# A change to a kernel

A Trainium2 kernel in Tile. Each change is traced through the code before it is run; then its result is given, and at the end why.

## The inputs

From the reference program:

~~~python
kernel_name = 'mk_recurrent_d1_jaxref_r2_63b9a3'
_drawn_inputs = setup_inputs
def setup_inputs(seed: int=0):
    np.random.seed(seed)
    _w = jnp.asarray
    def _L0_attn_setup():
        import jax, jax.numpy as jnp
        import numpy as np
        import math
        B, L, D, N = (8, 2048, 512, 16)
        key = jax.random.key(seed)
        k1, k2, k3, k4, k5, k6 = jax.random.split(key, 6)
        return {'x': jax.random.normal(k1, (B, L, D), dtype=jnp.float32), 'delta': jax.random.normal(k2, (D, N, 1), dtype=jnp.float32), 'alpha': jax.random.normal(k3, (D, N, 1), dtype=jnp.float32), 'beta': jax.random.normal(k4, (D, N, 1), dtype=jnp.float32), 'gamma': jax.random.normal(k5, (D, N), dtype=jnp.float32), 'omega': jax.random.normal(k6, (D,), dtype=jnp.float32)}
    _L0_attn_in = _L0_attn_setup()
    def _L0_ffn_setup():
        import jax, jax.numpy as jnp
        import numpy as np
        D_MODEL = 512
        NUM_EXPERTS = 8
        TOP_K = 2
        key = jax.random.key(seed)
        ks = jax.random.split(key, 5)
        scale = 1.0 / np.sqrt(D_MODEL)
        x = jax.random.normal(ks[0], (4, 1024, D_MODEL), dtype=jnp.float32)
        We = jax.random.uniform(ks[1], (NUM_EXPERTS, D_MODEL, D_MODEL), jnp.float32, -scale, scale)
        be = jax.random.uniform(ks[2], (NUM_EXPERTS, D_MODEL), jnp.float32, -scale, scale)
        Wg = jax.random.uniform(ks[3], (NUM_EXPERTS, D_MODEL), jnp.float32, -scale, scale)
        bg = jax.random.uniform(ks[4], (NUM_EXPERTS,), jnp.float32, -scale, scale)
        return {'x': x, 'We': We, 'be': be, 'Wg': Wg, 'bg': bg}
    _L0_ffn_in = _L0_ffn_setup()
    _d = {'L0_attn_x': _L0_attn_in['x'], 'L0_attn_delta': _L0_attn_in['delta'], 'L0_attn_alpha': _L0_attn_in['alpha'], 'L0_attn_beta': _L0_attn_in['beta'], 'L0_attn_gamma': _L0_attn_in['gamma'], 'L0_attn_omega': _L0_attn_in['omega'], 'L0_ffn_We': _L0_ffn_in['We'], 'L0_ffn_be': _L0_ffn_in['be'], 'L0_ffn_Wg': _L0_ffn_in['Wg'], 'L0_ffn_bg': _L0_ffn_in['bg']}
    _x0 = _d['L0_attn_x']
    _d['L0_attn_x'] = jax.random.normal(jax.random.fold_in(jax.random.key(seed), 1), (2, 4096, 512), dtype=_x0.dtype)
    del _x0
    return _d
def setup_inputs(seed=0):
    import zlib
    import numpy as np
    out = dict(_drawn_inputs(seed))
    spreads = {}
    factors = {'L0_ffn_be': 4.592}
    for name, (base, spread) in spreads.items():
        noise = np.random.default_rng([zlib.crc32(name.encode()), seed]).standard_normal(out[name].shape)
        drawn = base * np.exp(spread * noise) if base else spread * noise
        out[name] = jnp.asarray(drawn.astype(out[name].dtype))
    for name, factor in factors.items():
        out[name] = (out[name] * factor).astype(out[name].dtype)
    return out
~~~

## The kernel

This version passes the check below. Lines that stand in the diff are not repeated here, as marked.

~~~python
from contextlib import ExitStack
import concourse.bass as bass
import concourse.tile as tile
from concourse import mybir
from concourse.masks import make_identity
from concourse._compat import with_exitstack
FP = mybir.dt.float32
BF = mybir.dt.bfloat16
U32 = mybir.dt.uint32
I32 = mybir.dt.int32
AF = mybir.ActivationFunctionType
ALU = mybir.AluOpType
AX = mybir.AxisListType
# ... lines 14 to 21 stand in the diff
    tc: tile.TileContext,
    x: bass.AP,
    x_rev: bass.AP,
    params: bass.AP,
    omega: bass.AP,
    w_e: bass.AP,
    b_e: bass.AP,
    w_g: bass.AP,
    b_g: bass.AP,
    out: bass.AP,
    n_batch: int,
):
    nc = tc.nc
    C, _, D = x_rev.shape
    T = C * P
    NE = w_e.shape[0]
    KD = D // P
    N = params.shape[2] * P // D
    GD = P // N
    G = D // GD
    CB = C // n_batch
    NT = C + NE - 1
    QD = D // 4
    GQ = QD // GD
# ... lines 46 to 56 stand in the diff
    o_idx = [const.tile([P, NT], U32, name=f"o_idx{r}") for r in range(2)]
# ... lines 58 to 64 stand in the diff
        return ap.to_broadcast(list(shape))
    with ExitStack() as ab:
        abc = ab.enter_context(tc.tile_pool(name="ab_const", bufs=1))
        xn = big[:, 0:4, :].rearrange("p i (c d) -> p c i d", d=QD)
        xs = [big[:, i, :].rearrange("p (c d) -> p d c", d=QD) for i in range(4)]
        steps = abc.tile([P, P + 1], FP)
        carry = abc.tile([P, NP * n_batch, CB], FP)
        lnq = abc.tile([P, G], FP)
        q_chunk = abc.tile([P, G], FP)
        coef_p = abc.tile([P, G, NP], FP)
        stats = abc.tile([P, C, 4], FP)
# ... lines 76 to 82 stand in the diff
            steps, pattern=[[1, P + 1]], base=0, channel_multiplier=0,
            allow_small_or_imprecise_dtypes=True,
        )
        with ExitStack() as ph0:
            su = ph0.enter_context(tc.tile_pool(name="setup", bufs=1))
            xtp = ph0.enter_context(tc.tile_pool(name="xnT", bufs=2))
            ps_t = ph0.enter_context(tc.tile_pool(name="ps_t", bufs=3, space=PSUM))
            ps_k = ph0.enter_context(tc.tile_pool(name="ps_k", bufs=1, space=PSUM))
            ps_g = ph0.enter_context(tc.tile_pool(name="ps_g", bufs=2, space=PSUM))
            def late(i, n, m):
                return big[:, i, (C - n) * QD : (C - n) * QD + m]
            LC = 4
# ... lines 95 to 101 stand in the diff
            wg_sb = su.tile([P, KD, 32], FP)
            nc.gpsimd.memset(wg_sb, 0.0)
            nc.sync.dma_start(out=par, in_=params)
            nc.sync.dma_start(out=om, in_=omega)
            nc.sync.dma_start(out=wg_sb[:, :, 0:NE], in_=w_g)
            nc.sync.dma_start(out=gate_b, in_=b_g.to_broadcast([P, NE]))
            pa = su.tile([P, 2, G], FP)
            q = su.tile([P, G], FP)
            coef = su.tile([P, G], FP)
            nc.scalar.activation(pa, par[:, 0:2, :], AF.Sigmoid)
            nc.vector.tensor_mul(q, pa[:, 0, :], pa[:, 1, :])
            nc.vector.tensor_scalar(q, q, -1.0, 1.0, ALU.mult, ALU.add)
            nc.scalar.activation(lnq, q, AF.Ln)
            nc.vector.tensor_mul(coef, pa[:, 0, :], par[:, 2, :])
            nc.vector.scalar_tensor_tensor(
                coef, par[:, 3, :], float(N) ** -0.5, coef, ALU.mult, ALU.mult
            )
            own = su.tile([P, GD], FP)
            nc.gpsimd.memset(own, 1.0)
            nc.gpsimd.affine_select(
                out=own, in_=own, compare_op=ALU.is_ge, fill=0.0,
                base=0, pattern=[[-N, GD]], channel_multiplier=1,
            )
            nc.gpsimd.affine_select(
                out=own, in_=own, compare_op=ALU.is_ge, fill=0.0,
                base=N - 1, pattern=[[N, GD]], channel_multiplier=-1,
            )
            nc.gpsimd.memset(coef_w, 0.0)
            for a in range(NR):
                nc.gpsimd.tensor_tensor(
                    coef_w.rearrange("p (b a) j -> p a b j", a=NR)[:, a, :, a * GD : (a + 1) * GD],
                    bc(own.unsqueeze(1), P, G // NR, GD),
                    bc(coef.rearrange("p (b a) -> p a b", a=NR)[:, a, :].unsqueeze(2), P, G // NR, GD),
                    ALU.mult,
                )
            nc.gpsimd.memset(kp, 0.0)
            k_ps = ps_k.tile([P, KD, P], FP)
            for dt in range(KD):
                for h in range(2):
                    ex = ex_b[h].rearrange("p (j a t) -> p j a t", j=NR, a=2)
                    rates = lnq.rearrange("p (k j a) -> p k j a", k=KD, j=NR)[
                        :, dt, :, 2 * h : 2 * h + 2
                    ]
                    nc.gpsimd.tensor_tensor(
                        ex, bc(steps[:, 0:P].unsqueeze(1).unsqueeze(1), P, NR, 2, P),
                        bc(rates.unsqueeze(3), P, NR, 2, P), ALU.mult,
                    )
                    flat = ex.rearrange("p j a t -> p (j a t)")
                    nc.scalar.activation(flat, flat, AF.Exp)
                    for a in range(2):
                        for j in range(NR):
                            g = dt * 16 + j * 4 + 2 * h + a
                            nc.tensor.matmul(
                                k_ps[32 * j : 32 * j + 32, dt, :], coef_w[:, g, :], ex[:, j, a, :],
                                start=h == 0 and a == 0, stop=h == 1 and a == 1,
                            )
            nc.vector.tensor_copy(kp[:, :, P - 1 : 2 * P - 1], k_ps)
            nc.vector.tensor_add(kp[:, :, P - 1], kp[:, :, P - 1], om)
            nc.sync.dma_start(out=k_dram.rearrange("(dt p) m -> p dt m", p=P), in_=kp)
            nc.scalar.activation(q_chunk, lnq, AF.Exp, scale=float(P))
            own_p = su.tile([P, NP], FP)
            nc.gpsimd.tensor_add(own_p, own[:, 0:NP], own[:, NP : 2 * NP])
            for i in range(2, NR):
                nc.gpsimd.tensor_add(own_p, own_p, own[:, i * NP : (i + 1) * NP])
            nc.gpsimd.tensor_tensor(
                coef_p, bc(own_p.unsqueeze(1), P, G, NP), bc(coef.unsqueeze(2), P, G, NP), ALU.mult
            )
            nc.gpsimd.memset(carry, 1.0)
            nc.gpsimd.memset(carry[:, :, 0:1], 0.0)
            nc.gpsimd.memset(flip, 0.0)
            nc.gpsimd.affine_select(
                out=flip, in_=flip, compare_op=ALU.not_equal, fill=1.0,
                base=1 - P, pattern=[[1, P]], channel_multiplier=1,
# ... lines 175 to 182 stand in the diff
                    nc.vector.bn_stats(st[:, i, :], xt[:, i, :])
                    nc.vector.bn_aggr(stats[:, c + i, 2:4], st[:, i, :])
                rstd = stats[:, c : c + LC, 3]
                nc.scalar.activation(rstd, rstd, AF.Sqrt, bias=eps)
                nc.vector.reciprocal(rstd, rstd)
                xnT = xnT_b[c // LC % 2].rearrange("p (k c t) -> p k c t", k=KD, c=LC)
                for i in range(LC):
                    engine = nc.gpsimd if i == LC - 1 else nc.vector
                    engine.tensor_scalar(
                        xn[:, c + i, :, :], xt[:, i, :].rearrange("p (i d) -> p i d", d=QD),
                        stats[:, c + i, 2:3], stats[:, c + i, 3:4], ALU.subtract, ALU.mult,
                    )
                    pt = ps_t.tile([P, KD, P], FP, tag="pt")
                    for k in range(KD):
                        nc.tensor.transpose(pt[:, k, :], xn[:, c + i, k, :], ident)
                    nc.scalar.copy(xnT[:, :, i, :], pt)
                lq = ps_g.tile([P, P], FP, tag="lq")
                for k in range(KD):
                    for i in range(LC):
                        nc.tensor.matmul(
                            lq[32 * i : 32 * i + 32, :], wg_sb[:, k, :], xnT[:, k, i, :],
                            start=k == 0, stop=k == KD - 1,
                        )
                lqs = xtp.tile([P, P], FP, tag="lqs")
                nc.scalar.copy(lqs, lq)
                lt = ps_t.tile([P, LC, 32], FP, tag="pt")
                nc.tensor.transpose(lt.rearrange("p c j -> p (c j)"), lqs, ident)
                nc.vector.tensor_add(
# ... lines 211 to 226 stand in the diff
        )
        nc.gpsimd.iota(
# ... lines 229 to 237 stand in the diff
        nc.gpsimd.memset(mask[:, :, 0:1], 0.0)
        nc.gpsimd.memset(ones, 1.0)
        nc.gpsimd.memset(tri, 1.0)
        nc.gpsimd.affine_select(
            out=tri, in_=tri, compare_op=ALU.is_gt, fill=0.0,
            base=0, pattern=[[1, P]], channel_multiplier=-1,
        )
        ohs = [rtile("oh0", None, BF), rtile("oh1", None, BF)]
        tmp = rtile("tmp")
# ... lines 247 to 353 stand in the diff
        def load_toep(g):
# ... lines 355 to 394 stand in the diff
                    P, NS * NP, n_batch, CB - 1,
# ... lines 396 to 411 stand in the diff
            return pys
        def outputs(u, i, pys, toep):
            g = u * NS + i
            for r in range(NR):
                for d in range(NP):
# ... lines 417 to 423 stand in the diff
                        )
# ... lines 425 to 495 stand in the diff
            spare[region] = at + n * width
# ... lines 497 to 519 stand in the diff
            for before in puts:
                tc.declare_no_dep(
                    put.ins, before.ins, reason="each token has one slot: other rows"
                )
            puts.append(put)
        held_e = {}
        def experts_of(r, j, engine):
            n = 4
            key = (r, j // n, engine)
            if key not in held_e:
                j0 = j // n * n
                j1 = min(j0 + n, NT)
                _, held_e[key] = nc.values_load_multi_w_load_instructions(
                    e_idx[r][0:1, j0:j1], engines=[engine], min_val=0, max_val=NE - 1,
                    skip_runtime_bounds_check_because="a count of NE - 1 comparisons",
                )
            return held_e[key][j % n]
        work_list = [(r, j) for r in range(2) for j in range(NT)]
        def x_of(i):
            r, j = work_list[i]
            if r == 1 and j < FIRST:
                return x_b[j]
            return yx_b[i % len(yx_b)][:, D : 2 * D]
        def fetch(i):
            r, j = work_list[i]
            if r == 0 or j < FIRST:
                gather(x_of(i), x, x_idx[r][:, j : j + 1])
            if r == 1:
                gather(sg_b[j % len(sg_b)], s_dram[:, :], x_idx[r][:, j : j + 1])
# ... lines 549 to 632 stand in the diff
):
    import numpy as np
    import concourse.bacc as bacc
    from concourse.bass_utils import run_bass_kernel_spmd
    x = np.asarray(L0_attn_x)
    B, L, D = x.shape
    N = np.asarray(L0_attn_gamma).shape[-1]
    NE = np.asarray(L0_ffn_We).shape[0]
    C, KD = B * L // P, D // P
    def by_state(a):
        return np.asarray(a).reshape(D * N // P, P).T
    arrays = {
        "x": x.reshape(C * P, D),
        "x_rev": x.reshape(C, P, D)[:, ::-1, :],
        "params": np.stack(
            [by_state(a) for a in (L0_attn_delta, L0_attn_alpha, L0_attn_beta, L0_attn_gamma)],
            axis=1,
        ),
        "omega": np.asarray(L0_attn_omega).reshape(KD, P).T,
        "w_e": np.asarray(L0_ffn_We).transpose(0, 2, 1),
        "b_e": np.asarray(L0_ffn_be).reshape(1, NE, D),
        "w_g": np.asarray(L0_ffn_Wg).T.reshape(KD, P, NE).transpose(1, 0, 2),
        "b_g": np.asarray(L0_ffn_bg).reshape(1, NE),
    }
    arrays = {f"in_{k}": np.ascontiguousarray(a) for k, a in arrays.items()}
    nc = bacc.Bacc("TRN2", target_bir_lowering=False, num_devices=1)
    args = [
        nc.dram_tensor(k, a.shape, mybir.dt.from_np(a.dtype), kind="ExternalInput").ap()
        for k, a in arrays.items()
    ]
    args.append(nc.dram_tensor("out_0", (C * P, D), FP, kind="ExternalOutput").ap())
    with tile.TileContext(nc) as tc:
        tile_ssm_then_moe(tc, *args, n_batch=B)
    r = run_bass_kernel_spmd(nc, [arrays], core_ids=[0])
    return r.results[0]["out_0"].reshape(B, L, D)
~~~

## The check

Each version is built for the chip and then run in the instruction-level simulator with its race detector on. The run must end, and the outputs must be finite and agree with the reference within bounds. A version can fail by a data race, a semaphore race, a deadlock, NaN or inf, wrong values, a read of memory that it has not written, or a refusal by the build. The simulator fills memory that was never written with NaN and refuses most reads of bytes that still belong to an earlier tile. Tile gives a tile its slot at its first write; tiles of one tag take their slots in the order in which the code first writes them, while other ready work may be reordered; a deadlock over slots is found when the kernel is built. The race detector takes semaphore waits and drains, with what follows from them, as order. Queue order serves between TensorE's matmuls and transposes, except in the row-tile case below; on another engine it does not order a compute instruction's write after an earlier compute instruction's read, whatever the distance. It also counts as data races, when nothing orders them, two engines on one PSUM bank and 32-partition quadrant, reads included; two matmuls from different row tiles of one tiling mode into one bank and quadrant; and two Pool instructions in which different Q7 cores both read or both write the same 16 partitions, the cores being counted from each operand's start partition. A wait on an engine's compute instruction covers its earlier compute instructions. Most reads of SBUF or PSUM bytes last written under another tensor's name are refused, padding included.

## Change 1, to the kernel above

~~~diff
--- before.py
+++ after.py
@@ -14,8 +14,30 @@
 P = 128
 EPS = 1e-5
 SX = 4
-AHEAD = 5
+AHEAD = 6
 NOWHERE = float(1 << 20)
+class InOrder:
+    def __init__(self, tc):
+        self.tc = tc
+        self.last = {}
+        self.info = mybir.DependencyInfo(
+            mybir.DependencyClass.NoSync, mybir.DependencyReason.SCHED_ONLY
+        )
+        for name in ("tensor", "vector", "scalar", "gpsimd", "sync"):
+            setattr(self, name, InOrderEngine(self, getattr(tc.nc, name)))
+    def follow(self, made):
+        before = self.last.get(made.ins.engine)
+        if before is not None:
+            self.tc.add_manual_dep(made.ins, before.name, self.info, reason="in order")
+        self.last[made.ins.engine] = made.ins
+        return made
+class InOrderEngine:
+    def __init__(self, order, engine):
+        self.order = order
+        self.engine = engine
+    def __getattr__(self, name):
+        make = getattr(self.engine, name)
+        return lambda *args, **kwargs: self.order.follow(make(*args, **kwargs))
 @with_exitstack
 def tile_ssm_then_moe(
     ctx: ExitStack,
@@ -46,11 +68,13 @@
     NR = 4
     NP = GD // NR
     NS = 4
+    TB = 4
     PSUM = bass.MemoryType.PSUM
     const = ctx.enter_context(tc.tile_pool(name="const", bufs=1))
     dram = ctx.enter_context(tc.tile_pool(name="dram", bufs=1, space=bass.MemoryType.DRAM))
     k_dram = dram.tile([D, 2 * P], FP)
     s_dram = dram.tile([T, D + SX], FP)
+    slot_dram = [dram.tile([NT * P, 1], FP, name=f"slot{r}") for r in range(2)]
     yx_dram = dram.tile([T, 2 * D], FP)
     ident = const.tile([P, P], FP)
     x_idx = [const.tile([P, NT], U32, name=f"x_idx{r}") for r in range(2)]
@@ -58,7 +82,8 @@
     e_idx = [const.tile([P, NT], I32, name=f"e_idx{r}") for r in range(2)]
     make_identity(nc, ident)
     eps = const.tile([P, 1], FP)
-    sm = const.tile([P, 4, 12], FP)
+    io = InOrder(tc)
+    sm = const.tile([P, 6, 12], FP)
     nc.gpsimd.memset(eps, EPS)
     big = const.tile([P, 5, QD * C], FP)
     def bc(ap, *shape):
@@ -76,7 +101,7 @@
         gate_b = abc.tile([P, NE], FP)
         flip = abc.tile([P, P], FP)
         logits = abc.tile([P, C, NE], FP)
-        ldk = ab.enter_context(tc.tile_pool(name="toep", bufs=3))
+        ldk = ab.enter_context(tc.tile_pool(name="toep", bufs=TB))
         state = ab.enter_context(tc.tile_pool(name="state", bufs=1))
         work = ab.enter_context(tc.tile_pool(name="ab_work", bufs=2))
         nc.gpsimd.iota(
@@ -95,7 +120,7 @@
             xt_b = [big[:, 4, i * LC * D : (i + 1) * LC * D] for i in range(3)]
             ex_b = [big[:, 4, (3 * LC + 2 * i) * D : (3 * LC + 2 * i + 2) * D] for i in range(2)]
             coef_w = late(0, 16, G * 32).rearrange("p (g j) -> p g j", j=32)
-            xnT_b = [su.tile([P, KD * LC * P], FP, name="xnT"), late(2, 16, KD * LC * P)]
+            xnT_b = [late(2, 16, KD * LC * P), late(3, 16, KD * LC * P)]
             kp = late(1, 8, KD * 2 * P).rearrange("p (k m) -> p k m", k=KD)
             par = su.tile([P, 4, G], FP)
             om = su.tile([P, KD], FP)
@@ -175,8 +200,8 @@
             )
             for c in range(0, C, LC):
                 if c == C - 24:
-                    xnT_b[1] = big[:, 4, 3 * LC * D : 4 * LC * D]
-                xt = xt_b[c // LC % 3].rearrange("p (c d) -> p c d", d=D)
+                    xt_b, xnT_b = xt_b[0:2], [xt_b[2], big[:, 4, 3 * LC * D : 4 * LC * D]]
+                xt = xt_b[c // LC % len(xt_b)].rearrange("p (c d) -> p c d", d=D)
                 nc.sync.dma_start(out=xt, in_=x_rev[c : c + LC].rearrange("c p d -> p c d"))
                 st = xtp.tile([P, LC, 6], FP, tag="st")
                 for i in range(LC):
@@ -211,16 +236,14 @@
                     logits[:, c : c + LC, :], lt[:, :, 0:NE], bc(gate_b.unsqueeze(1), P, LC, NE)
                 )
         rt = ab.enter_context(tc.tile_pool(name="route", bufs=1))
-        rt2 = ab.enter_context(tc.tile_pool(name="route2", bufs=2))
         def rtile(name, shape=None, dt=FP):
             return rt.tile(shape or [P, C, NE], dt, name=name)
         iota_e = rtile("iota_e", [P, NE])
-        iota_s = rtile("iota_s", [P, P], BF)
         iota_f = rtile("iota_f", [P, P])
         mask = rtile("mask", [P, NE, C], BF)
         tri = rtile("tri", [P, P], BF)
         ones = rtile("ones", [P, P], BF)
-        back = rtile("back", [P, 1])
+        token = rtile("token", [P, C])
         nc.gpsimd.iota(
             iota_e, pattern=[[1, NE]], base=-NE, channel_multiplier=0,
             allow_small_or_imprecise_dtypes=True,
@@ -229,9 +252,8 @@
             iota_f, pattern=[[1, P]], base=0, channel_multiplier=0,
             allow_small_or_imprecise_dtypes=True,
         )
-        nc.gpsimd.tensor_copy(iota_s, iota_f)
         nc.gpsimd.iota(
-            back, pattern=[[1, 1]], base=P - 1, channel_multiplier=-1,
+            token, pattern=[[P, C]], base=P - 1, channel_multiplier=-1,
             allow_small_or_imprecise_dtypes=True,
         )
         nc.gpsimd.memset(mask, 1.0)
@@ -247,107 +269,97 @@
         tmp2 = logits
         tops = [rtile("top0", [P, C]), rtile("top1", [P, C])]
         first = rtile("first", [P, C])
-        lo = [rtile(f"lo{r}", [P, C]) for r in range(2)]
-        hi = [rtile(f"hi{r}", [P, C]) for r in range(2)]
-        i32 = rtile("i32", [P, 2, C], I32)
+        slots = [rtile(f"slots{r}", [P, C], U32) for r in range(2)]
         te = rtile("te", [P, 5, NE])
         te_i = rtile("te_i", [P, NE], I32)
-        ef = rtile("ef", [P, 2, NT])
-        ts = rtile("ts", [P, 2, NT])
+        ef = rtile("ef", [P, NT])
+        by_slot = rtile("by_slot", [P, P])
+        nc.gpsimd.memset(ef, NOWHERE)
+        for r in range(2):
+            nc.sync.dma_start(out=slot_dram[r].rearrange("(p j) o -> p (j o)", j=NT), in_=ef)
         def top2():
             for r in range(2):
                 top, oh = tops[r], ohs[r]
-                nc.vector.tensor_reduce(top, logits, AX.X, ALU.max)
-                nc.vector.tensor_tensor(
+                io.vector.tensor_reduce(top, logits, AX.X, ALU.max)
+                io.vector.tensor_tensor(
                     oh, logits, bc(top.unsqueeze(2), P, C, NE), ALU.is_equal
                 )
-                nc.vector.scalar_tensor_tensor(
+                io.vector.scalar_tensor_tensor(
                     tmp, oh, -float(NE), bc(iota_e.unsqueeze(1), P, C, NE), ALU.mult, ALU.add
                 )
-                nc.vector.tensor_reduce(first, tmp, AX.X, ALU.min)
-                nc.vector.tensor_scalar(first, first, float(NE), None, ALU.add)
-                nc.vector.tensor_tensor(
+                io.vector.tensor_reduce(first, tmp, AX.X, ALU.min)
+                io.vector.tensor_scalar(first, first, float(NE), None, ALU.add)
+                io.vector.tensor_tensor(
                     oh, bc(iota_e.unsqueeze(1), P, C, NE), bc(first.unsqueeze(2), P, C, NE),
                     ALU.is_equal,
                 )
                 if r == 0:
-                    nc.vector.scalar_tensor_tensor(
+                    io.vector.scalar_tensor_tensor(
                         logits, oh, -3.0e38, logits, ALU.mult, ALU.add
                     )
-            nc.vector.tensor_sub(first, tops[0], tops[1])
-            nc.scalar.activation(stats[:, :, 0], first, AF.Sigmoid)
-            nc.scalar.activation(stats[:, :, 1], first, AF.Sigmoid, scale=-1.0)
-        def positions(r, ps_r):
-            oh = ohs[r]
-            flat = oh.rearrange("p c e -> p (c e)")
-            pre = ps_r.tile([P, C, NE], FP, tag="rt", name=f"pre{r}")
-            tot = ps_r.tile([P, C, NE], FP, tag="tot", name=f"tot{r}")
-            nc.tensor.matmul(tot.rearrange("p c e -> p (c e)"), ones, flat, start=True, stop=True)
-            nc.tensor.matmul(pre.rearrange("p c e -> p (c e)"), tri, flat, start=True, stop=True)
-            by_e = tmp.rearrange("p c e -> p (c e)").rearrange("p (e c) -> p e c", e=NE)
-            upto = tmp2.rearrange("p c e -> p (c e)").rearrange("p (e c) -> p e c", e=NE)
-            nc.vector.tensor_copy(by_e, tot.rearrange("p c e -> p e c"))
-            nc.vector.tensor_tensor_scan(
+            io.vector.tensor_sub(first, tops[0], tops[1])
+            io.scalar.activation(stats[:, :, 0], first, AF.Sigmoid)
+            io.scalar.activation(stats[:, :, 1], first, AF.Sigmoid, scale=-1.0)
+        by_e = tmp.rearrange("p c e -> p (c e)").rearrange("p (e c) -> p e c", e=NE)
+        upto = tmp2.rearrange("p c e -> p (c e)").rearrange("p (e c) -> p e c", e=NE)
+        def count(r):
+            tot = ps_r.tile([P, C, NE], FP, tag="rt", name=f"tot{r}")
+            io.tensor.matmul(
+                tot.rearrange("p c e -> p (c e)"), ones, ohs[r].rearrange("p c e -> p (c e)"),
+                start=True, stop=True,
+            )
+            io.vector.tensor_copy(by_e, tot.rearrange("p c e -> p e c"))
+            io.vector.tensor_tensor_scan(
                 upto.rearrange("p e c -> p (e c)"), mask.rearrange("p e c -> p (e c)"),
                 by_e.rearrange("p e c -> p (e c)"), 0.0, ALU.mult, ALU.add,
             )
             n_t, ends, starts, one = (te[:, i, :] for i in range(4))
-            nc.vector.tensor_scalar(te_i, upto[:, :, C - 1], float(P - 1), None, ALU.add)
-            nc.vector.tensor_scalar(te_i, te_i, 7, None, ALU.arith_shift_right)
-            nc.vector.tensor_copy(n_t, te_i)
-            nc.vector.memset(one, 1.0)
-            nc.vector.tensor_tensor_scan(ends, one, n_t, 0.0, ALU.mult, ALU.add)
-            nc.vector.tensor_sub(starts, ends, n_t)
-            nc.vector.tensor_scalar(starts, starts, float(P), None, ALU.mult)
-            nc.vector.memset(ef[:, 0, :], 0.0)
+            io.vector.tensor_scalar(te_i, upto[:, :, C - 1], float(P - 1), None, ALU.add)
+            io.vector.tensor_scalar(te_i, te_i, 7, None, ALU.arith_shift_right)
+            io.vector.tensor_copy(n_t, te_i)
+            io.vector.memset(one, 1.0)
+            io.vector.tensor_tensor_scan(ends, one, n_t, 0.0, ALU.mult, ALU.add)
+            io.vector.tensor_sub(starts, ends, n_t)
+            io.vector.tensor_scalar(starts, starts, float(P), None, ALU.mult)
+            io.vector.memset(ef, 0.0)
             for e in range(NE - 1):
-                nc.vector.scalar_tensor_tensor(
-                    ef[:, 0, :], iota_f[:, 0:NT], ends[:, e : e + 1], ef[:, 0, :],
-                    ALU.is_ge, ALU.add,
-                )
-            nc.vector.tensor_copy(e_idx[r], ef[:, 0, :])
-            nc.vector.tensor_sub(upto, upto, by_e)
-            nc.vector.tensor_add(upto, upto, bc(starts.unsqueeze(2), P, NE, C))
-            nc.vector.tensor_add(tmp, pre, upto.rearrange("p e c -> p c e"))
-            nc.vector.tensor_mul(tmp, tmp, oh)
-            nc.vector.tensor_reduce(first, tmp, AX.X, ALU.add)
-            nc.vector.tensor_copy(i32[:, 0, :], first)
-            nc.vector.tensor_scalar(i32[:, 1, :], i32[:, 0, :], 127, None, ALU.bitwise_and)
-            nc.vector.tensor_copy(lo[r], i32[:, 1, :])
-            nc.vector.tensor_scalar(i32[:, 1, :], i32[:, 0, :], 7, None, ALU.arith_shift_right)
-            nc.vector.tensor_copy(hi[r], i32[:, 1, :])
-        def table_step(r, c, tab):
-            at = rt2.tile([P, P], BF, tag="at")
-            nc.vector.tensor_scalar(at, iota_s, lo[r][:, c : c + 1], None, ALU.is_equal)
-            val = rt2.tile([P, 2, NT], BF, tag="val")
-            vals = [float(c + 1), back]
-            for f in range(2):
-                nc.vector.tensor_scalar(
-                    val[:, f, :], iota_s[:, 0:NT], hi[r][:, c : c + 1], vals[f],
-                    ALU.is_equal, ALU.mult,
-                )
-            nc.tensor.matmul(
-                tab.rearrange("p f j -> p (f j)"), at,
-                val.rearrange("p f j -> p (f j)"), start=c == 0, stop=c == C - 1,
-            )
-        def table_end(r, tab):
-            nc.vector.tensor_copy(ts, tab)
-            row, none = ef[:, 0, :], ef[:, 1, :]
-            nc.vector.scalar_tensor_tensor(
-                row, ts[:, 0, :], float(P), ts[:, 1, :], ALU.mult, ALU.add
-            )
-            nc.vector.tensor_scalar(
-                x_idx[r], row, float(-P), 0.0, ALU.add, ALU.max
-            )
-            nc.vector.tensor_scalar(
-                none, ts[:, 0, :], 0.0, NOWHERE + P, ALU.is_equal, ALU.mult
-            )
-            nc.vector.scalar_tensor_tensor(
-                o_idx[r], row, float(-P), none, ALU.add, ALU.add
-            )
+                io.vector.scalar_tensor_tensor(
+                    ef, iota_f[:, 0:NT], ends[:, e : e + 1], ef, ALU.is_ge, ALU.add
+                )
+            io.vector.tensor_copy(e_idx[r], ef)
+            io.vector.tensor_sub(upto, upto, by_e)
+            io.vector.tensor_add(upto, upto, bc(starts.unsqueeze(2), P, NE, C))
+        def place(r):
+            pre = ps_r.tile([P, C, NE], FP, tag="rt", name=f"pre{r}")
+            io.tensor.matmul(
+                pre.rearrange("p c e -> p (c e)"), tri, ohs[r].rearrange("p c e -> p (c e)"),
+                start=True, stop=True,
+            )
+            io.vector.tensor_add(tmp, pre, upto.rearrange("p e c -> p c e"))
+            io.vector.tensor_mul(tmp, tmp, ohs[r])
+            io.vector.tensor_reduce(first, tmp, AX.X, ALU.add)
+            io.vector.tensor_copy(slots[r], first)
+        kept = {0: [], 1: []}
+        def tell(r, c):
+            put = io.gpsimd.indirect_dma_start(
+                out=slot_dram[r][:, :],
+                out_offset=bass.IndirectOffsetOnAxis(ap=slots[r][:, c : c + 1], axis=0),
+                in_=token[:, c : c + 1], in_offset=None, bounds_check=NT * P - 1, oob_is_err=False,
+            )
+            for before in kept[r]:
+                tc.declare_no_dep(put.ins, before.ins, reason="each token has its own slot")
+            kept[r].append(put)
+        def read_slots(r):
+            io.gpsimd.dma_start(
+                out=by_slot[0:NT, :], in_=slot_dram[r].rearrange("(j p) o -> j (p o)", p=P)
+            )
+        def index(r):
+            ts = ps_r.tile([P, NT], FP, tag="rt", name=f"ts{r}")
+            io.tensor.transpose(ts, by_slot[0:NT, :], ident[0:NT, 0:NT])
+            io.vector.tensor_copy(o_idx[r], ts)
+            io.vector.tensor_scalar(x_idx[r], ts, float(T - 1), None, ALU.min)
         ps_w = ab.enter_context(tc.tile_pool(name="ps_w", bufs=1, space=PSUM))
-        ps_h = ab.enter_context(tc.tile_pool(name="ps_h", bufs=1, space=PSUM))
-        ps_y = ab.enter_context(tc.tile_pool(name="ps_y", bufs=NR, space=PSUM))
+        ps_y = ab.enter_context(tc.tile_pool(name="ps_y", bufs=NR + 2, space=PSUM))
         ps_r = ab.enter_context(tc.tile_pool(name="ps_r", bufs=1, space=PSUM))
         adds = state.tile([P, NS * NP, n_batch, CB], FP)
         nc.gpsimd.memset(adds[:, :, :, 0:1], 0.0)
@@ -355,40 +367,45 @@
             chans = slice(g * GD, (g + 1) * GD)
             toep = ldk.tile([P, GD, P], FP, tag="toep")
             src = k_dram[chans, 0:P]
-            nc.sync.dma_start(
+            io.sync.dma_start(
                 out=toep,
                 in_=bass.AP(src.tensor, src.offset, [[1, P], [2 * P, GD], [1, P]]),
             )
             return toep
-        def states(u):
+        def powers_of(u):
             gs = slice(u * NS, (u + 1) * NS)
             powers = work.tile([P, NS, P + 1], FP, tag="powers")
-            nc.gpsimd.tensor_tensor(
+            io.gpsimd.tensor_tensor(
                 powers, bc(steps.unsqueeze(1), P, NS, P + 1),
                 bc(lnq[:, gs].unsqueeze(2), P, NS, P + 1), ALU.mult,
             )
-            nc.scalar.activation(powers, powers, AF.Exp)
+            io.scalar.activation(powers, powers, AF.Exp)
             decay = work.tile([P, NS, NP * C], FP, tag="decay", bufs=1)
-            nc.gpsimd.tensor_tensor(
+            io.gpsimd.tensor_tensor(
                 decay, bc(carry.rearrange("p s c -> p (s c)").unsqueeze(1), P, NS, NP * C),
                 bc(q_chunk[:, gs].unsqueeze(2), P, NS, NP * C), ALU.mult,
             )
-            pw = ps_w.tile([P, NS, P], FP)
+            return powers, decay
+        def turn_powers(u, powers):
+            pw = ps_w.tile([P, NS, P], FP, tag="hw")
             for i in range(NS):
-                nc.tensor.transpose(pw[:, i, :], powers[:, i, 0:P], ident)
+                io.tensor.transpose(pw[:, i, :], powers[:, i, 0:P], ident)
             w = work.tile([P, NS, P], FP, tag="w", bufs=1)
-            nc.vector.tensor_copy(w, pw)
-            ph = ps_h.tile([P, NS, NP, C], FP)
+            io.vector.tensor_copy(w, pw)
+            return w
+        def states(u, w, decay):
+            gs = slice(u * NS, (u + 1) * NS)
+            ph = ps_w.tile([P, NS, NP, C], FP, tag="hw")
             for i in range(NS):
                 g = u * NS + i
                 for r in range(NR):
                     at = g % GQ * GD + r * NP
-                    nc.tensor.matmul(
+                    io.tensor.matmul(
                         ph[32 * r : 32 * r + 32, i, :, :], w[:, i, 32 * r : 32 * r + 32],
                         xs[g // GQ][:, at : at + NP, :], start=True, stop=True,
                     )
             by_seq = ph.rearrange("p i d (b c) -> p (i d) b c", b=n_batch)
-            nc.vector.tensor_mul(
+            io.vector.tensor_mul(
                 adds[:, :, :, 1:CB], by_seq[:, :, :, 0 : CB - 1],
                 bc(
                     coef_p[:, gs, :].rearrange("p g d -> p (g d)").unsqueeze(2).unsqueeze(3),
@@ -396,16 +413,16 @@
                 ),
             )
             s = work.tile([P, NS, NP, C], FP, tag="s")
-            nc.vector.tensor_tensor_scan(
+            io.vector.tensor_tensor_scan(
                 s.rearrange("p i d c -> p (i d c)"), decay.rearrange("p i c -> p (i c)"),
                 adds.rearrange("p d b c -> p (d b c)"), 0.0, ALU.mult, ALU.add,
             )
-            return powers, s
+            return s
         def outputs_begin(u, powers, s):
             pys = [ps_y.tile([P, NS, NP, C], FP, tag="py", name=f"py{r}") for r in range(NR)]
             for i in range(NS):
                 for r in range(NR):
-                    nc.tensor.matmul(
+                    io.tensor.matmul(
                         pys[r][:, i, :, :], powers[32 * r : 32 * r + 32, i, 1 : P + 1],
                         s[32 * r : 32 * r + 32, i, :, :], start=i == 0, stop=False,
                     )
@@ -417,7 +434,7 @@
                     ch = r * NP + d
                     for h in range(2):
                         half = slice(h * P // 2, (h + 1) * P // 2)
-                        nc.tensor.matmul(
+                        io.tensor.matmul(
                             pys[r][half, i, d, :], toep[:, ch, half],
                             xs[g // GQ][:, g % GQ * GD + ch, :],
                             start=False, stop=i == NS - 1 and d == NP - 1,
@@ -425,71 +442,89 @@
         def outputs_end(u, sq, pys):
             to = sq.rearrange("p c (s i r d) -> p s r i d c", i=NS, r=NR, d=NP)
             for r in range(NR):
-                nc.scalar.copy(to[:, u * NS % GQ // NS, r], pys[r])
+                copy = io.scalar.copy if r < NR - 1 else io.vector.tensor_copy
+                copy(to[:, u * NS % GQ // NS, r], pys[r])
         def keep_stats():
             ps = ps_r.tile([P, C, 4], FP, tag="rt", name="ps_stats")
-            nc.tensor.matmul(
+            io.tensor.matmul(
                 ps.rearrange("p c v -> p (c v)"), flip, stats.rearrange("p c v -> p (c v)"),
                 start=True, stop=True,
             )
             sf = tmp.rearrange("p c e -> p (c e)")[:, 0 : 4 * C].rearrange("p (c v) -> p c v", v=4)
-            nc.vector.tensor_copy(sf, ps)
-            nc.sync.dma_start(
+            io.vector.tensor_copy(sf, ps)
+            io.sync.dma_start(
                 out=s_dram[:, D : D + 4].rearrange("(c p) v -> p c v", p=P), in_=sf
             )
-        todo = []
-        tabs = {}
-        def open_table(r):
-            tabs[r] = ps_r.tile([P, 2, NT], FP, tag="tot", name=f"tab{r}")
-        todo.append([top2])
-        todo.append([lambda: positions(0, ps_r)])
-        todo.append([keep_stats])
-        todo.append([lambda: open_table(0)])
-        for c in range(0, C, 4):
-            todo.append([lambda c=c, i=i: table_step(0, c + i, tabs[0]) for i in range(4)])
-        todo.append([lambda: table_end(0, tabs[0])])
-        todo.append([lambda: positions(1, ps_r)])
-        todo.append([lambda: open_table(1)])
-        for c in range(0, C, 4):
-            todo.append([lambda c=c, i=i: table_step(1, c + i, tabs[1]) for i in range(4)])
-        todo.append([lambda: table_end(1, tabs[1])])
         w_all = big[:, 1:3, :].rearrange("p i (e k d) -> p (i e) k d", k=KD, d=D)
-        def load_experts(half):
-            for e in range(half * NE // 2, (half + 1) * NE // 2):
-                nc.sync.dma_start(out=w_all[:, e], in_=w_e[e].rearrange("(k p) h -> p k h", p=P))
-        held = states(0)
-        sq = None
+        def load_expert(e, half):
+            ks = slice(half * KD // 2, (half + 1) * KD // 2)
+            io.sync.dma_start(
+                out=w_all[:, e, ks], in_=w_e[e].rearrange("(k p) h -> p k h", p=P)[:, ks]
+            )
+        NC = 8
+        def store(qi, part):
+            cs = slice(part * C // NC, (part + 1) * C // NC)
+            io.sync.dma_start(
+                out=s_dram[:, D * qi // 4 : D * (qi + 1) // 4].rearrange(
+                    "(c p) d -> p c d", p=P
+                )[:, cs],
+                in_=sq_of(qi)[:, cs],
+            )
+        def sq_of(qi):
+            return big[:, (4, 0, 4, 0)[qi], :].rearrange("p (c d) -> p c d", d=QD)
+        between = {}
+        def at(n, f, *args):
+            between.setdefault(n, []).append((f, args))
+        at(0, top2)
+        for r in range(2):
+            at(3 + 4 * r, count, r)
+            at(5 + 4 * r, place, r)
+            for c in range(C):
+                at(6 + 22 * r + c // 3, tell, r, c)
+            at(28 + 22 * r, read_slots, r)
+            at(31 + 22 * r, index, r)
+        at(12, keep_stats)
+        for e in range(NE):
+            for half in range(2):
+                at(GQ * 2 + 1 + 4 * e + 2 * half, load_expert, e, half)
+        for qi in range(3):
+            for part in range(NC):
+                at(GQ * (qi + 1) + 2 + part, store, qi, part)
+        toeps = {g: load_toep(g) for g in range(TB - 1)}
+        powers, decay, s_in = {}, {}, {}
+        for u in range(2):
+            powers[u], decay[u] = powers_of(u)
+            s_in[u] = states(u, turn_powers(u, powers[u]), decay[u])
         for u in range(G // NS):
-            if u * NS % GQ == 0:
-                qi = u * NS // GQ
-                sq = big[:, (4, 0, 4, 0)[qi], :].rearrange("p (c d) -> p c d", d=QD)
-                if qi >= 2:
-                    load_experts(qi - 2)
-            ahead = states(u + 1) if (u + 1) * NS < G else None
-            pys = outputs_begin(u, *held)
+            pys = outputs_begin(u, powers.pop(u), s_in.pop(u))
+            ahead = u + 2 if (u + 2) * NS < G else None
             for i in range(NS):
-                toep = load_toep(u * NS + i)
-                if todo:
-                    for f in todo.pop(0):
-                        f()
-                outputs(u, i, pys, toep)
-            outputs_end(u, sq, pys)
-            held = ahead
-            if (u + 1) * NS % GQ == 0:
-                nc.sync.dma_start(
-                    out=s_dram[:, qi * QD : (qi + 1) * QD].rearrange("(c p) d -> p c d", p=P),
-                    in_=sq,
-                )
-        while todo:
-            for f in todo.pop(0):
-                f()
+                g = u * NS + i
+                if g + TB - 1 < G:
+                    toeps[g + TB - 1] = load_toep(g + TB - 1)
+                if ahead and i == 0:
+                    powers[ahead], decay[ahead] = powers_of(ahead)
+                if ahead and i == 2:
+                    w = turn_powers(ahead, powers[ahead])
+                outputs(u, i, pys, toeps.pop(g))
+                for f, args in between.pop(g, []):
+                    f(*args)
+            if ahead:
+                s_in[ahead] = states(ahead, w, decay[ahead])
+            outputs_end(u, sq_of(u * NS // GQ), pys)
+        assert not between, between
+        io.sync.dma_start(
+            out=big[:, 4, 0 : NE * D].rearrange("p (e d) -> p e d", d=D),
+            in_=b_e.to_broadcast([P, NE, D]),
+        )
+        for part in range(NC):
+            store(3, part)
     with ExitStack() as cc:
         mp = cc.enter_context(tc.tile_pool(name="more", bufs=1))
         ps_t = cc.enter_context(tc.tile_pool(name="ps_t2", bufs=2, space=PSUM))
         ps_e = cc.enter_context(tc.tile_pool(name="ps_e", bufs=4, space=PSUM))
         w_sb = big[:, 1:3, :].rearrange("p i (e k d) -> p (i e) k d", k=KD, d=D)
         be_sb = big[:, 4, 0 : NE * D].rearrange("p (e d) -> p e d", d=D)
-        nc.sync.dma_start(out=be_sb, in_=b_e.to_broadcast([P, NE, D]))
         spare = {4: NE * D, 3: 0, 0: 0}
         def buffers(n, region, width):
             at = spare[region]
@@ -497,23 +532,24 @@
             assert spare[region] <= QD * C
             return [big[:, region, at + i * width : at + (i + 1) * width] for i in range(n)]
         FIRST = AHEAD + 1
-        xn_b = buffers(2, 4, D) + buffers(1, 3, D)
-        xnT_b = buffers(2, 4, D) + buffers(1, 3, D)
-        yx_b = buffers(2, 4, 2 * D) + buffers(4, 3, 2 * D)
-        yx_b += [mp.tile([P, 2 * D], FP, name=f"yx{i}") for i in range(3)]
-        sg_b = buffers(5, 3, D + SX) + [mp.tile([P, D + SX], FP, name=f"sg{i}") for i in range(3)]
+        def more(n, width, name):
+            return [mp.tile([P, width], FP, name=f"{name}{i}") for i in range(n)]
+        xn_b = buffers(2, 4, D) + more(1, D, "xn")
+        xnT_b = buffers(2, 4, D) + more(2, D, "xnT")
+        yx_b = buffers(2, 4, 2 * D) + buffers(5, 3, 2 * D) + more(4, 2 * D, "yx")
+        sg_b = buffers(4, 3, D + SX) + more(6, D + SX, "sg")
         y_b = buffers(4, 0, D)
-        g_b = buffers(4, 0, D)
+        g_b = buffers(3, 0, D)
         o_b = buffers(4, 0, D)
-        x_b = buffers(4, 0, D) + [mp.tile([P, D], FP, name=f"x{i}") for i in range(FIRST - 4)]
+        x_b = buffers(5, 0, D) + more(FIRST - 5, D, "x")
         def gather(to, of, idx):
-            nc.gpsimd.indirect_dma_start(
+            io.gpsimd.indirect_dma_start(
                 out=to, out_offset=None, in_=of,
                 in_offset=bass.IndirectOffsetOnAxis(ap=idx, axis=0),
             )
         puts = []
         def scatter(to, r, j, of):
-            put = nc.gpsimd.indirect_dma_start(
+            put = io.gpsimd.indirect_dma_start(
                 out=to, out_offset=bass.IndirectOffsetOnAxis(ap=o_idx[r][:, j : j + 1], axis=0),
                 in_=of, in_offset=None, bounds_check=T - 1, oob_is_err=False,
             )
@@ -549,84 +585,114 @@
         def fetch_first(i):
             r, j = work_list[i]
             gather(yx_b[i % len(yx_b)], yx_dram[:, :], x_idx[r][:, j : j + 1])
+        def mean_of(i):
+            m = sm[:, i % 6, :]
+            io.vector.bn_stats(m[:, 0:6], x_of(i))
+            io.vector.bn_aggr(m[:, 6:8], m[:, 0:6])
+            io.scalar.activation(m[:, 8:9], m[:, 7:8], AF.Sqrt, bias=eps)
         def normalise(i):
             r, j = work_list[i]
             if r == 0:
-                m = sm[:, i % 4, :]
-                nc.vector.bn_stats(m[:, 0:6], x_of(i))
-                nc.vector.bn_aggr(m[:, 6:8], m[:, 0:6])
-                nc.scalar.activation(m[:, 8:9], m[:, 7:8], AF.Sqrt, bias=eps)
-                nc.vector.reciprocal(m[:, 8:9], m[:, 8:9])
+                m = sm[:, i % 6, :]
+                io.vector.reciprocal(m[:, 8:9], m[:, 8:9])
                 mean, rstd = m[:, 6:7], m[:, 8:9]
             else:
                 sg = sg_b[j % len(sg_b)]
                 mean, rstd = sg[:, D + 2 : D + 3], sg[:, D + 3 : D + 4]
-            nc.vector.tensor_scalar(
+            io.vector.tensor_scalar(
                 xn_b[i % len(xn_b)], x_of(i), mean, rstd, ALU.subtract, ALU.mult
             )
         def turn(i):
             xn = xn_b[i % len(xn_b)]
             pt = ps_t.tile([P, KD, P], FP)
             for k in range(KD):
-                nc.tensor.transpose(pt[:, k, :], xn[:, k * P : (k + 1) * P], ident)
-            nc.scalar.copy(xnT_b[i % len(xnT_b)], pt.rearrange("p k t -> p (k t)"))
+                io.tensor.transpose(pt[:, k, :], xn[:, k * P : (k + 1) * P], ident)
+            io.scalar.copy(xnT_b[i % len(xnT_b)], pt.rearrange("p k t -> p (k t)"))
         def expert(i):
             r, j = work_list[i]
             e = experts_of(r, j, mybir.EngineType.PE)
             xnT = xnT_b[i % len(xnT_b)]
             pe = ps_e.tile([P, D], FP, tag="pe")
             for k in range(KD):
-                nc.tensor.matmul(
+                io.tensor.matmul(
                     pe, xnT[:, k * P : (k + 1) * P],
                     w_sb[:, bass.ds(e, 1), k, :].rearrange("p e d -> p (e d)"),
                     start=k == 0, stop=k == KD - 1,
                 )
             return pe
-        def combine(i, pe):
+        def bias_of(i):
             r, j = work_list[i]
             e = experts_of(r, j, mybir.EngineType.DVE)
-            be = be_sb[:, bass.ds(e, 1), :].rearrange("p e d -> p (e d)")
+            return be_sb[:, bass.ds(e, 1), :].rearrange("p e d -> p (e d)")
+        def weights_of(i):
+            sg = sg_b[work_list[i][1] % len(sg_b)]
+            return sg[:, D : D + 1], sg[:, D + 1 : D + 2]
+        def end_first(i, pe):
+            r, j = work_list[i]
             yx = yx_b[i % len(yx_b)]
-            if r == 0:
-                nc.vector.tensor_add(yx[:, 0:D], pe, be)
-                scatter(yx_dram[:, :], r, j, yx)
-                return
-            sg = sg_b[j % len(sg_b)]
-            w1, w2 = sg[:, D : D + 1], sg[:, D + 1 : D + 2]
+            io.vector.tensor_add(yx[:, 0:D], pe, bias_of(i))
+            scatter(yx_dram[:, :], r, j, yx)
+        def take_first(i):
+            w1, w2 = weights_of(i)
+            io.scalar.activation(
+                y_b[i % len(y_b)], yx_b[i % len(yx_b)][:, 0:D], AF.Copy, scale=w1
+            )
+        def add_bias(i):
+            w1, w2 = weights_of(i)
             y = y_b[i % len(y_b)]
-            nc.scalar.activation(y, yx[:, 0:D], AF.Copy, scale=w1)
-            nc.vector.scalar_tensor_tensor(y, be, w2, y, ALU.mult, ALU.add)
-            nc.vector.scalar_tensor_tensor(y, pe, w2, y, ALU.mult, ALU.add)
-            nc.scalar.activation(g_b[i % len(g_b)], y, AF.Silu)
+            io.vector.scalar_tensor_tensor(y, bias_of(i), w2, y, ALU.mult, ALU.add)
+        def add_expert(i, pe):
+            w1, w2 = weights_of(i)
+            y = y_b[i % len(y_b)]
+            io.vector.scalar_tensor_tensor(y, pe, w2, y, ALU.mult, ALU.add)
+            io.scalar.activation(g_b[i % len(g_b)], y, AF.Silu)
         def put_out(i):
             r, j = work_list[i]
             g, o = g_b[i % len(g_b)], o_b[i % len(o_b)]
-            nc.vector.tensor_mul(g, g, sg_b[j % len(sg_b)][:, 0:D])
-            nc.vector.tensor_add(o, g, yx_b[i % len(yx_b)][:, D : 2 * D])
+            io.vector.tensor_mul(g, g, sg_b[j % len(sg_b)][:, 0:D])
+            io.vector.tensor_add(o, g, yx_b[i % len(yx_b)][:, D : 2 * D])
             scatter(out, r, j, o)
         n = len(work_list)
         for i in range(AHEAD):
             fetch(i)
-        for i in range(2):
+        for i in range(3):
+            mean_of(i)
             normalise(i)
-        turn(0)
-        for i, (r, j) in enumerate(work_list):
-            if i == NT:
-                for ii in range(NT, NT + AHEAD):
-                    fetch_first(ii)
+            if i < 2:
+                turn(i)
+        held = None
+        for i in range(n + 1):
+            r = work_list[i][0] if i < n else 1
+            ended = work_list[i - 1][0] if i else None
             if i + AHEAD < n:
                 fetch(i + AHEAD)
-                if i >= NT:
-                    fetch_first(i + AHEAD)
+            if i + 3 < NT:
+                mean_of(i + 3)
+            if ended == 0:
+                end_first(i - 1, held)
+            if i == NT:
+                for ii in range(NT, NT + AHEAD + 1):
+                    fetch_first(ii)
+            elif i > NT and i + AHEAD < n:
+                fetch_first(i + AHEAD)
+            if ended == 1:
+                add_expert(i - 1, held)
+            if i + 3 < n:
+                normalise(i + 3)
             if i + 2 < n:
-                normalise(i + 2)
-            if i + 1 < n:
-                turn(i + 1)
-            pe = expert(i)
-            combine(i, pe)
-            if i > NT:
+                turn(i + 2)
+            if i < n:
+                pe = expert(i)
+            if i >= NT:
+                if i == NT:
+                    take_first(i)
+                if i < n:
+                    add_bias(i)
+                if i + 1 < n:
+                    take_first(i + 1)
+            if ended == 1:
                 put_out(i - 1)
-        put_out(n - 1)
+            held = pe
 def kernel(
     L0_attn_x, L0_attn_delta, L0_attn_alpha, L0_attn_beta, L0_attn_gamma, L0_attn_omega,
     L0_ffn_We, L0_ffn_be, L0_ffn_Wg, L0_ffn_bg,
~~~

### Trace

1. Hunks in order.
- `AHEAD` 5 to 6. `InOrder` chains each `io.*` instruction behind the previous one on its engine (NoSync).
- `TB = 4`; `slot_dram[r]` [NT*P, 1]; `sm` grows to 6 slots; `toep` has 4 bufs.
- `xnT_b` moves to `late(2,16)` and `late(3,16)`. At c = C-24 both `xt_b` and `xnT_b` are swapped.
- Routing: the matmul tables give way to `count`, `place`, `tell` (scatter), `read_slots` and `index`. `ef` becomes [P, NT].
- PSUM: `ps_h` is merged into `ps_w` under tag "hw", `ps_y` has 6 bufs, and `ps_r` keeps only tag "rt".
- `states` is split and runs two ahead; one `pys` copy goes to VectorE; stores and expert loads are scheduled by `at`.
- The `be` load moves up. The expert phase gets new buffer counts and a deeper pipeline.

2. Constants: C=64, T=8192, D=512, N=16, GD=8, G=64, QD=128, GQ=16, NT=71, NS=4, NP=2. The loop runs u = 0..15 and g = 0..63. Each region of `big` holds 8192 floats, column c*128+d.

3. Setup aliasing. `late(i,16,2048)` is columns 6144..8191, the place of chunks 48..63 of `xn`. Does `xn` reach them while they serve as xnT? The swap is at c=40, before chunk 48 is written. After it `xt_b` has two buffers: c=40 gives 10%2=0, c=44 gives 1. `xnT_b` is then `xt_b[2]` (region 4, 4096..6143), last read at c=32, and 6144..8191 (`ex_b`). All of these are views of one tile, so Tile orders them. Closed.

4. PSUM banks in the main phase. Tag "hw": `pw` is 4*128 floats and `ph` is 4*2*64 = 512 floats, one bank. `ps_y` takes 6 banks. Tag "rt": [C, NE] = 512 floats, one bank. The total is 8 and fits. The "rt" tiles tot0, pre0, tot1, ps_stats, pre1, ts0 and ts1 are each read straight after their write, so one slot passes along in code order.

5. Keys of `at`. top2 is 0; count is 3 and 7; place is 5 and 9. tell r=0 covers 6..27 and r=1 covers 28..49. read_slots is 28 and 50; index is 31 and 53; keep_stats is 12. `load_expert` is 33+4e+2h, whose largest value is 33+28+2 = 63. `store` is 18..25, 34..41 and 50..57. Every key is at most 63, so `assert not between` holds.

6. Shared scratch. count0 (3) writes `by_e` and `upto`, place0 (5) reads them, then count1 (7) and place1 (9) do the same. keep_stats at 12 reuses `tmp` after place1. `ef` is memset to NOWHERE and copied to both `slot_dram`, and the VectorE `memset(ef, 0.0)` follows those reads as a tracked write. `by_slot` is read by index0 at 31 before read_slots(1) at 50.

7. Slot table values. `token[p, c]` = 127 - p + 128c is the original row of a reversed chunk. The largest slot is below 71*128. `read_slots` puts slot j*128+p at `by_slot[j, p]`, and the transpose gives `ts[p, j]`. `o_idx` keeps 2^20 for empty slots, which `bounds_check=T - 1` drops. `x_idx` is clamped to 8191. At key 28, read_slots(0) follows tell(0,63) at 27. The indices within each scatter are unique. The printed `rtile` default is FP and `slot_dram` is FP, so no cast arises.

8. Expert loads over `xs`. `w_all` is `big[:, 1:3]` split "(i e) k d": e 0..3 lie in region 1 and e 4..7 in region 2, 2048 floats each, and a half is 1024 floats. Region 1 is `xs[1]`, read for g 16..31, and its loads fall at 33..47, so they are safe. Region 2 is `xs[2]`, read by `outputs` for g 32..47. e=4 loads at 33+16 = 49 and 51, after g=47. `states(ahead)` reads `xs[2]` for g up to 47 at u=9. No early overwrite occurs.

9. `sq` regions. qi=0 writes region 4 at u 0..3, with `outputs_end(3)` after g=15, and is stored at 18..25. qi=1 writes region 0 from `outputs_end(4)`, after g=19, when `xs[0]` is finished; it is stored at 34..41. qi=2 writes region 4 from the end of u=8 (g=35), after 25; it is stored at 50..57. qi=3 writes region 0 from the end of u=12 (g=51), after 41. The `be` load into region 4 comes after store(2). Closed.

10. Ring slots under engine order. "powers" has 2 bufs, from `work` with bufs=2. The prologue fills both with powers[0] and powers[1]. In u=0, `powers_of(2)` at i=0 needs the slot of powers[0], whose readers are `turn_powers` and `outputs_begin(0)`, both already issued. That passes. "s" has 2 bufs, and s_in[2] at the end of u=0 takes the slot of s[0], read in `outputs_begin(0)`. "decay" has bufs=1, and decay[1] follows `states(0)`. decay[2] is written at i=0 and read at the end of u=0. "toep": load g+3 takes the slot of g-1, already consumed.

11. `ps_y` with 6 bufs. pys(u+1) needs two slots freed by `outputs_end(u)`, which does not depend on later PE work. `ph` is written after `w` has read `pw`. No cycle forms. The VectorE copy reads pys[3], a bank of its own.

12. Expert buffer sums. Region 4: 4096+1024+1024+2048 = 8192. Region 3: 5120 + 4*516 = 7184. Region 0: 16*512 = 8192. All satisfy the assert. Ring lengths: xn 3, xnT 4, yx 11, sg 10, y 4, g 3, o 4, x 7 = FIRST.

13. Pipeline, r=0. At trip i, fetch(i+6) writes yx slot (i+6)%11 while i-1..i+5 are live, 8 of 11. xn: normalise(i+3) reuses the slot of i, turned at trip i-2. In the prologue xn 0..2 are written and 0, 1 are turned; turn(2) comes at i=0 after normalise(3), which takes slot 0. xnT: turn(i+2) reuses i-2. sm has 6 slots.

14. Boundary. For r=1 with j<7, x is gathered into `x_b` at trips 65..71 (items 71..77). normalise(71) at trip 68 reads `x_b[0]` and sg. At i=71, `end_first(70)` precedes `fetch_first(71..77)`, whose slots 5..10, 0 avoid slot 70%11 = 4. From i=72, fetch_first(78) is issued, and `normalise(78)` reads its x at trip 75. take_first(i+1) reads data already fetched. sg: fetch(i+6) takes the slot of j-4, last read by put_out at an earlier trip. g: add_expert(i-1) and put_out(i-1) run in the same trip. At the last trip, i=142, add_expert and put_out(141) finish.

15. SBUF. `big` is 160 KiB. `toep` gains 4 KiB, `token`, `slots` and `by_slot` add about 1.3 KiB, and the removed tiles return some of it. The `more` pool is 2+4+16+12.1+4 = about 38 KiB, near 200 KiB with `const`, under the roughly 208 KiB that the Trainium skill page "SBUF — State Buffer" gives as usable. The main-phase total is not formed exactly here.

16. Weighing. No fault is certain. The open risks are SBUF space in the main phase and the register loads of `experts_of`, which sit outside the `io` chain. The riskiest new access is `read_slots` after the unordered scatters. `declare_no_dep` is applied only between puts, so the read keeps its dependency on them. A pass is forecast.

Verdict before the run: it passes the check (chance of passing: 66 in 100).

### Result

The version failed with a data race.

~~~text
RaceCondition: Single-core race (core 0)
READ(slot0_62) without proper synchronization with prior op WRITE(slot0_62) that updates DMASW1_49 to 256, but this READ only waited on DMASW1_49 >= 240. Both are SDMA packets (numbered per (queue, engine) ring, over the whole run, in the order their producers registered them): prior is packet #121 on SWDGE queue 0 (qPoolDynamic) engine 0; current is packets on SWDGE queue 0 (qPoolDynamic) engines 0,1,2,3,4,5,6,7,8,9,10,11,12,13,14,15 (#122 on engine 0): one is a single packet on engine 0 and the other is sprayed over several engines, of which that one is not known to move, alone, the bytes bo [cut]
Prior Instruction I-2407 :  PL DMACopy wait:S[DMASW1_49]>=240 out=[dt.float32@slot0_62_set:[[1, 9088], [1, 1]]] in=[dt.float32@token_1245_set+54:[[64, 128], [1, 1]], dt.uint32@slots0_1260_set+54:[[64, 128], [1, 1]], R[Pool_val_9087_2405]] queue=qPoolDynamic mode=Copy oob_is_err=False cce_op=AluOpType.bypass single_packet=False ant_dge_precooked=False  update:S[DMASW1_49]+=16
Current Instruction I-2565 :  PL DMACopy wait:S[DMASW2_49]>=240 out=[dt.float32@by_slot_1265_set:[[128, 71], [1, 128]]] in=[dt.float32@slot0_62_set:[[128, 71], [1, 128]]] queue=qPoolDynamic mode=Copy oob_is_err=True cce_op=AluOpType.bypass single_packet=False ant_dge_precooked=False  update:S[DMASW2_49]+=16
~~~

## Trying a fix

READ is `read_slots(0)`; the WRITE (`token_1245_set+54`) is `tell(0, 54)`, on `DMASW1_49`. The put brings that count to 256, but the read is covered only to 240. The end of the message is cut. `io` chains each put to the preceding Pool instruction, but `declare_no_dep` likely also drops that edge when it is another put. Key 24 has `powers_of(8)` on Pool directly before put 54, so only that put stays behind it; puts 55 to 63 run early. The count fits: puts held in r=1 are c = 0, 12, 24, 36, 48, 60, so 63 + 58 = 121 DMAs precede put 54, and the read is #122. The read's dependency likely reaches only the newest whole-table writer. A repair can make that writer imply all earlier ones. Dropping the exemption does so at its source; `scatter` into `yx_dram` has a gather between puts.

~~~diff
--- before.py
+++ after.py
@@ -340,14 +340,10 @@
             io.vector.tensor_reduce(first, tmp, AX.X, ALU.add)
             io.vector.tensor_copy(slots[r], first)
-        kept = {0: [], 1: []}
         def tell(r, c):
-            put = io.gpsimd.indirect_dma_start(
+            io.gpsimd.indirect_dma_start(
                 out=slot_dram[r][:, :],
                 out_offset=bass.IndirectOffsetOnAxis(ap=slots[r][:, c : c + 1], axis=0),
                 in_=token[:, c : c + 1], in_offset=None, bounds_check=NT * P - 1, oob_is_err=False,
             )
-            for before in kept[r]:
-                tc.declare_no_dep(put.ins, before.ins, reason="each token has its own slot")
-            kept[r].append(put)
         def read_slots(r):
             io.gpsimd.dma_start(
~~~

Each put into `slot_dram[r]` now waits for the completion of the one before it, so the read's wait for put 63 covers all 64, and the Pool chain keeps code order. All added edges point forward in the code, so no cycle should form, and no tile grows. The remaining risk is a second fault in the expert phase, whose `scatter` keeps its exemption and whose gathers of `yx_dram` come directly after put 70. A pass is somewhat more likely than not. Chance of passing: 66 in 100.

The patched version passed the check.

The run confirms that ordering the puts closes the race; the patched version was not run on a chip. The waits between puts are more order than needed, as the slots are distinct, and give up the overlap of the scatters. The reordering of puts is an inference that no run tested alone. `scatter` keeps its exemption; it passes, and no printed line shows its cover.

## Why change 1 failed

The rule is in the Trainium skill page "DMA: Bandwidth & Descriptors": a DMA that reads what an earlier DMA wrote must wait on that DMA's completion semaphore, and a shared queue does not order them. The `InOrder` edge is `NoSync`, so even where it holds it is no such wait. Before the change no DMA stood here: matmuls built the tables, and `table_end` copied them out of PSUM.

On a chip the read could find `NOWHERE` in slots not yet landed, and those tokens would be dropped.

The trace in hindsight. Step 16 named the right access and closed it wrongly: "`declare_no_dep` is applied only between puts, so the read keeps its dependency on them." That assumed the builder keeps a completion wait on each of 64 mutually unordered writers. No printed line adds such a wait. Step 7 leaned on issue order: "At key 28, read_slots(0) follows tell(0,63) at 27." That is the order of the calls; the only printed link is `InOrder`, whose edge is `DependencyClass.NoSync`.

The kernel before the change has the same idiom in `scatter`, with `yx_dram` read by `fetch_first`. Those lines pass in the patched version too.

Two small statements are off, and neither bears on the race. Step 6 has `place0` read both `by_e` and `upto`; `place` reads only `upto` and overwrites `tmp`, the tensor under `by_e`. Step 4 lists `ps_stats` before `pre1`, though `place` runs at 9 and `keep_stats` at 12.

To carry over. When `declare_no_dep` unorders several DMA writes into one tensor, check that semaphore waits and drains, with what follows from them, put whatever later reads or overwrites their bytes after the completion of every one of those writes that it overlaps. Issue order on the same queue does not count as such a wait.
